# A change to a kernel

A Trainium2 kernel in raw Bass. Each change is traced through the code before it is run; then its result is given, and at the end why.

## The inputs

From the reference program:

~~~python
kernel_name = 'mk_conv_seq_d1_conv_nhwc768_a81cee'
_drawn_inputs = setup_inputs
def setup_inputs(seed: int = 0):
    np.random.seed(seed)
    _w = jnp.asarray
    def _rec_inputs():
        import jax
        import jax.numpy as jnp
        _gk = jax.random.key(seed)
        x = -4.65e-05 + 0.9999 * jax.random.normal(jax.random.fold_in(_gk, 1), (4, 128, 128, 768), jnp.float32)
        return x
    x = _rec_inputs()
    def _L0_conv_setup():
        import jax, jax.numpy as jnp
        import numpy as np
        B, H, W, C = (4, 128, 128, 768)
        NUM_BLOCKS = 8
        BLOCK = C // NUM_BLOCKS
        HSF = 1
        SCALE = 0.02
        LAMBD = 0.01
        HARD_FRAC = 1.0
        def softshrink(v, lambd):
            return jnp.where(v > lambd, v - lambd, jnp.where(v < -lambd, v + lambd, 0.0))
        key = jax.random.key(seed)
        ks = jax.random.split(key, 5)
        return {'x': jax.random.normal(ks[0], (B, H, W, C), dtype=jnp.float32), 'w1': SCALE * jax.random.normal(ks[1], (2, NUM_BLOCKS, BLOCK, BLOCK * HSF), dtype=jnp.float32), 'b1': SCALE * jax.random.normal(ks[2], (2, NUM_BLOCKS, BLOCK * HSF), dtype=jnp.float32), 'w2': SCALE * jax.random.normal(ks[3], (2, NUM_BLOCKS, BLOCK * HSF, BLOCK), dtype=jnp.float32), 'b2': SCALE * jax.random.normal(ks[4], (2, NUM_BLOCKS, BLOCK), dtype=jnp.float32)}
    _L0_conv_all = _L0_conv_setup()
    _L0_conv_in = {k: v for k, v in _L0_conv_all.items() if k in ('w1', 'b1', 'w2', 'b2', )}
    del _L0_conv_all
    return {
        "x": x,
        "L0_conv_w1": _L0_conv_in["w1"],
        "L0_conv_b1": _L0_conv_in["b1"],
        "L0_conv_w2": _L0_conv_in["w2"],
        "L0_conv_b2": _L0_conv_in["b2"],
    }
def setup_inputs(seed=0):
    import zlib
    import numpy as np
    out = dict(_drawn_inputs(seed))
    spreads = {}
    factors = {'L0_conv_b1': 8.0}
    for name, (base, spread) in spreads.items():
        noise = np.random.default_rng([zlib.crc32(name.encode()), seed]).standard_normal(out[name].shape)
        drawn = base * np.exp(spread * noise) if base else spread * noise
        out[name] = jnp.asarray(drawn.astype(out[name].dtype))
    for name, factor in factors.items():
        out[name] = (out[name] * factor).astype(out[name].dtype)
    return out
~~~

## The kernel

This version passes the check below. Parts that the changes do not touch are left out, as marked.

~~~python
from contextlib import ExitStack
import concourse.bass as bass
from concourse import mybir
ACT = mybir.ActivationFunctionType
ALU = mybir.AluOpType
F32 = mybir.dt.float32
F32R = mybir.dt.float32r
B, H, W, C = 4, 128, 128, 768
NB = 8
CB = C // NB
LAMBD = 0.01
HC = H // 2 + 1
HS = H // 2 - 1
HALF = 64
KW = W // 2 + 1
PAIRS = 2
STEPS = B * NB // PAIRS
BIG = 128
SMALL = 2 * CB - BIG
CUT = BIG - CB
CG = 4
LINE_SIZES = [CG] * 22 + [3, 2, 2, 1]
LINE_GROUPS = [(sum(LINE_SIZES[:i]), n) for i, n in enumerate(LINE_SIZES)]
NG = len(LINE_GROUPS)
assert sum(LINE_SIZES) == CB and NG % 2 == 0
RING = 5
# ... lines 27 to 42 stand in the diff
NU = len(GROUP_PAIRS)
EDGES = 1
PARTS = [(u, h) for u in range(NU) for h in range(-(-len(GROUP_PAIRS[u]) // 2))]
NP = len(PARTS)
LATE = 12
FOLD_ROWS = 10
FOLDS = -(-HALF // FOLD_ROWS)
# ... lines 50 to 55 stand in the diff
PIECES = HALF // LOAD_ROWS
STORES = 2 * len(STORE_AFTER)
COLS = {}
_at = 0
for _name, _n in (("fwd_w", W), ("fwd_w_odd", W), ("fwd_h", H), ("inv_h", H), ("inv_w_even", W), ("inv_w_odd", W),
                  ("merge_even", H), ("merge_odd", H)):
    COLS[_name] = (_at, _at + _n)
    _at += _n
TABLE = _at
FWD = 2 * W
MIX = {}
_at = 0
for _name, _n in (("w1_small_small", 2 * SMALL), ("w1_big", 2 * CB), ("w2_big", 2 * CB), ("w1_small_big", BIG),
                  ("w2_small", 2 * CB), ("b1", 2), ("b2", 2 * CB)):
    MIX[_name] = (_at, _at + _n)
    _at += _n
MIXED = _at
# ... lines 73 to 116 left out
def mixing_layout(w1, b1, w2, b2):
    import numpy as np
    w1, b1, w2, b2 = (np.asarray(a, dtype=np.float32) for a in (w1, b1, w2, b2))
    out = np.zeros((NB, 128, MIXED), np.float32)
    def part(name):
        a, b = MIX[name]
        return out[:, :, a:b]
    for name, w in (("w1_big", w1), ("w2_big", w2)):
# ... lines 125 to 127 left out
    for lo in (0, SMALL):
        rows = slice(lo, lo + SMALL)
        o = part("w1_small_big")
        o[:, rows, 0:CB], o[:, rows, CB:] = w1[1][:, CUT:], w1[0][:, CUT:, 0:CUT]
        o = part("w2_small")
        o[:, rows, 0:CB], o[:, rows, CB:] = w2[1][:, CUT:], w2[0][:, CUT:]
        part("w1_small_small")[:, rows, rows] = w1[0][:, CUT:, CUT:]
        part("b1")[:, rows, 1] = b1[1][:, CUT:]
# ... lines 136 to 138 left out
def build(nc, x, mix, table, out):
    with ExitStack() as ctx:
        def sb(name, shape, dt=F32):
# ... lines 142 to 168 stand in the diff
        cleared = sem("cleared")
        x_loaded = [[sem(f"x_loaded{p}_{i}") for i in range(PIECES)] for p in range(PAIRS)]
        stored = [sem(f"stored{p}") for p in range(PAIRS)]
# ... lines 172 to 180 left out
        line_done = sem("line_done")
        line_act = sem("line_act")
        line_dve = sem("line_dve")
# ... lines 184 to 202 left out
        shrunk = sem("shrunk")
        merge_done = sem("merge_done")
# ... lines 205 to 227 stand in the diff
        Z_BANK, BIG_BANK, SMALL_BANK, OUT_BANK = 0, 1, 3, 4
        E_BANK = OUT_BANK + 1
        ROW0_BANK = 4
        def line_bank(stage, g):
            return (g + ROW0_BANK + 1) % 8 if stage == 0 else g % 8
        def row_bank(g):
# ... lines 234 to 249 stand in the diff
            c, n = LINE_GROUPS[g]
            return ring[g % RING][:, 0:n, 0:127], xs[p][:, 1:128, c:c + n].rearrange("p h c -> p c h")
        def pack_moves(g, a=0, b=128):
            c, n = LINE_GROUPS[g]
            return ring[g % RING][:, 0:n, a:b], ydg[:, a:b, c:c + n].rearrange("p k c -> p c k")
        def spectrum(kw):
            if kw in (0, KW - 1):
                return yedge, (0 if kw == 0 else 2)
            return ydg, 2 * kw
        def evens(u):
            return [a for a, _ in GROUP_PAIRS[u]]
        def odds(u):
            return [b for _, b in GROUP_PAIRS[u] if b is not None]
# ... lines 263 to 276 left out
        def out_banks(u, h):
            bank = OUT_BANK + 2 * out_set(u, h)
            return slice(bank, bank + 2)
        def set_before(u, h):
            return max([part_at(*o) for o in PARTS[:part_at(u, h) - 1] if out_set(*o) == out_set(u, h)], default=0)
        def small_rows(u):
            return BIG if odds(u) else SMALL
        def odd_rows(g):
            return max(HG * g, 1), min(HG * g + HG, H // 2)
        def mirror(t, a, b):
            return t[:, H - a:H - b:-1, :]
        with nc.Block() as block:
            @block.sync
            def _(sp):
                sp.dma_start(tab[:, 0:FWD], table[:, 0:FWD]).then_inc(fwd_loaded, 16)
                def load_x(n, b, p):
                    src = x[bass.ds(b, 1), :, :, bass.ds(n * CB, CB)].rearrange("o h w c -> (o w) h c")
                    for i in range(PIECES):
                        a, e = i * LOAD_ROWS, (i + 1) * LOAD_ROWS
                        for lo, hi in ((a, e + (e == HALF)), (H + 1 - e, H + 1 - max(a, 1))):
                            sp.dma_start(xs[p][:, lo:hi, :], src[:, lo:hi, :]).then_inc(x_loaded[p][i], 16)
                def load_weights(n):
                    sp.dma_start(wts[:], mix[bass.ds(n, 1)].rearrange("o p c -> (o p) c")).then_inc(weights_loaded, 16)
                load_x(0, 0, 0)
                sp.dma_start(tab[:, FWD:TABLE], table[:, FWD:TABLE]).then_inc(table_loaded, 16)
                load_weights(0)
                load_x(0, 1, 1)
                def step(t, last):
                    for p in range(PAIRS):
                        q = t * PAIRS + p
                        if p == PAIRS - 1 and not last:
                            sp.wait_ge(shrunk, NP * q + NP)
                            load_weights((q + 1) // B)
                        b = q % B
                        dst = out[bass.ds(b, 1), :, :, bass.ds(q // B * CB, CB)].rearrange("o h w c -> (o w) h c")
# ... lines 312 to 318 stand in the diff
                            a = e
                        sp.wait_ge(stored[p], (t + 1) * 16 * STORES)
                        if not last:
                            load_x((q + PAIRS) // B, (q + PAIRS) % B, p)
                with sp.Fori(0, STEPS - 1) as t:
                    step(t, False)
                step(STEPS - 1, True)
            @block.tensor
# ... lines 327 to 332 stand in the diff
                    for g in range(NG):
                        bank = line_bank(0, g)
# ... lines 335 to 341 stand in the diff
                        pe.wait_ge(line_pack_sems[who], PACKED_A[who] * q + upto(packer_a, g, who))
                        for j in range(LINE_GROUPS[g][1]):
                            o = ps[:, bank, j * 128:(j + 1) * 128]
                            slot = ring[g % RING][:, j, :]
                            pe.matmul(o[0:HALF], slot[:, 0:HALF], mat("fwd_w"), start=True, stop=True)
                            mm = pe.matmul(o[HALF:127], slot[:, HALF:127], mat("fwd_w_odd"), start=True, stop=True)
                        mm.then_inc(line_done, 1)
# ... lines 349 to 355 stand in the diff
                            pe.wait_ge(tail_packed, RING * q + g + 1)
                        for j in range(LINE_GROUPS[g][1]):
# ... lines 358 to 366 stand in the diff
                    if h == 0 and u in (1, 2):
                        pe.wait_ge(zbig_ready, NP * q + part_at(u - 1, 0))
# ... lines 369 to 373 left out
                    for k, kw in enumerate([a for a, _ in pairs] + [b for _, b in pairs if b is not None]):
                        t, s = spectrum(kw)
                        mm = pe.matmul(ps[:, z_bank(u, h), k * H:(k + 1) * H],
                                       t[:, s:s + 2, :].rearrange("p k c -> p (k c)")[:, 0:BIG], mat("fwd_h"),
                                       start=True, stop=True)
                    mm.then_inc(zbig_done, 1)
                def fwd_small(q, u):
                    if u > 1:
                        pe.wait_ge(zbig_ready, NP * q + last_part(u))
                    for k, pair in enumerate(GROUP_PAIRS[u]):
                        for i, kw in enumerate(pair):
                            if kw is not None:
                                t, s = spectrum(kw)
                                mm = pe.matmul(ps[i * SMALL:(i + 1) * SMALL, z_bank(u, "small"), k * H:(k + 1) * H],
                                               t[:, s + 1, CUT:CB], mat("fwd_h"), start=True, stop=True)
                    mm.then_inc(zsmall_done, 1)
                def mix1_whole(q, u):
# ... lines 391 to 394 left out
                    n = len(evens(u)) * H
                    for i in range(halves(u)):
                        cols = slice(i * n, (i + 1) * n)
                        o = ps[:, BIG_BANK + i, 0:n]
# ... lines 399 to 404 left out
                    for i in range(halves(u)):
                        cols = slice(i * n, (i + 1) * n)
                        mm = pe.matmul(ps[:, BIG_BANK + i, 0:n], w1_parts(w1hi)[1], zlo[:, cols], start=False, stop=False)
                    mm.then_inc(split_read, 1)
                    r = small_rows(u)
                    o = ps[0:r, SMALL_BANK, 0:n]
                    hi, lo = (w1_parts(w)[0][0:r, 0:r] for w in (w1hi, w1lo))
# ... lines 412 to 415 left out
                def mix1_columns(q, u):
                    n = len(evens(u)) * H
                    for i in range(halves(u)):
                        mm = pe.matmul(ps[i * SMALL:(i + 1) * SMALL, SMALL_BANK, 0:n],
                                       mix_part("w1_big")[:, BIG:2 * CB], zbig[u % 2][:, i * n:(i + 1) * n],
                                       start=False, stop=True)
                    mm.then_inc(small_mixed, 1)
                def mix1_rows(q, u):
                    n = len(evens(u)) * H
                    hi, lo = w1_parts(w1hi)[2], w1_parts(w1lo)[2]
                    zh, zl = zsmall_hi[u % 2], zsmall_lo[u % 2]
                    for w, z, stop in ((lo, zh, False), (hi, zh, False), (hi, zl, True)):
                        for i in range(halves(u)):
                            half = slice(i * SMALL, (i + 1) * SMALL)
                            mm = pe.matmul(ps[:, BIG_BANK + i, 0:n], w[half], z[half, 0:n], start=False, stop=stop)
                    mm.then_inc(big_mixed, 1)
                def mix2_outputs(u, h):
                    for k in range(len(part_pairs(u, h))):
                        for i in range(halves(u)):
                            yield (ps[:, out_banks(u, h).start + i, k * 2 * CB:(k + 1) * 2 * CB], 2 * h + k, i, k == 0)
                def mix2_whole(q, u):
                    pe.wait_ge(hbig_ready, NU * q + u + 1)
                    n = len(evens(u))
                    for h in range(-(-n // 2)):
                        if set_before(u, h):
                            pe.wait_ge(bias_done, NP * q + set_before(u, h))
                        for o, pair, i, first in mix2_outputs(u, h):
                            k = i * n + pair
                            mm = pe.matmul(o, hbig[:, k * H:(k + 1) * H], mix_part("w2_big"),
                                           start=first, stop=False, skip_group_check=True)
                    mm.then_inc(hbig_read, 1)
                def mix2_rows(q, u):
                    pe.wait_ge(hsmall_ready, NU * q + u + 1)
                    for h in range(-(-len(evens(u)) // 2)):
                        for o, pair, i, _ in mix2_outputs(u, h):
                            half = slice(i * SMALL, (i + 1) * SMALL)
                            mm = pe.matmul(o, hsmall[half, pair * H:(pair + 1) * H], mix_part("w2_small")[half],
                                           start=False, stop=True, skip_group_check=True)
                        mm.then_inc(mix2_done, 1)
                def merge(q):
                    pe.wait_ge(shrunk, NP * q + part_at(EDGES, 0))
                    pe.wait_ge(bias_done, NP * q + part_at(NU - 3, 0))
                    o = ps[:, E_BANK, 0:2 * CB].rearrange("p (k c) -> p k c", k=2)
                    pe.matmul(o, mat("merge_even"), edge[:, :, 0:CB], start=True, stop=False)
                    pe.matmul(o, mat("merge_odd"), edge[:, :, CB:2 * CB], start=False, stop=True).then_inc(merge_done, 1)
                def keep_warm(q, n):
# ... lines 462 to 490 stand in the diff
                    for p in range(PAIRS):
# ... lines 492 to 498 stand in the diff
                            if it == 1 and p == 0:
                                pe.wait_ge(signs_set, t + 1)
# ... lines 501 to 524 left out
                        inverse_lines(q)
                        first_rows(q)
                        for g in range(1, NF):
                            rows(q, g)
            @block.scalar
            def _(act):
                def pack_lines(q, p, g):
                    if g >= RING:
                        act.wait_ge(line_done, lines_before(q, 0, g - RING) + 1)
                    act.copy(*line_pack_moves(p, g)).then_inc(line_packed_act, 1)
# ... lines 535 to 551 stand in the diff
                    act.wait_ge(row0_copied, q + 1)
                    act.dma_start(ydg[127:128, :, :], row0[:]).then_inc(row0_moved, 16)
                    act.dma_start(yedge[127:128, 0:4:2, :],
                                  row0[0:2]).then_inc(row0_moved, 16)
                def early_pack(q, g):
                    act.wait_ge(shrunk, NP * q + last_part(NU - 3))
# ... lines 558 to 563 stand in the diff
                    dst = zbig[u % 2][:, 0:m * n].rearrange("p (i n) -> p i n", i=m)[:, :, 2 * h * H:2 * h * H + k]
                    act.copy(dst, ps[:, z_bank(u, h), 0:m * k].rearrange("p (i n) -> p i n", i=m)).then_inc(zbig_ready, 1)
                def round_big(q, u):
# ... lines 567 to 569 left out
                    n = halves(u) * len(evens(u)) * H
                    act.copy(zhi[:, 0:n], zbig[u % 2][:, 0:n]).then_inc(zhi_ready, 1)
                def round_small(q, u):
# ... lines 573 to 575 left out
                    n, r = len(GROUP_PAIRS[u]) * H, small_rows(u)
                    act.copy(zsmall_hi[u % 2][0:r, 0:n],
                             ps[0:r, z_bank(u, "small"), 0:n]).then_inc(zsmall_hi_ready, 1)
                def relu(q, u):
                    n, r, m = len(evens(u)) * H, small_rows(u), halves(u)
# ... lines 581 to 584 left out
                    act.activation(hbig[:, 0:m * n].rearrange("p (i n) -> p i n", i=m),
                                   ps[:, BIG_BANK:BIG_BANK + m, 0:n], ACT.Relu, bias=b1[:, 0:1]).then_inc(hbig_ready, 1)
# ... lines 587 to 589 left out
                    act.activation(hsmall[0:r, 0:n], ps[0:r, SMALL_BANK, 0:n], ACT.Relu,
                                   bias=b1[0:r, 1:2]).then_inc(hsmall_ready, 1)
                def step(t, last):
# ... lines 593 to 599 stand in the diff
                            w = wts[CB:BIG, a:b].rearrange("p (i c) -> p i c", i=2)[:, :, 0:CB]
                            act.mul(w, w, -1.0)
                            a = MIX["w1_small_big"][0]
                            w = wts[:, a:a + 2 * BIG].rearrange("p (i c) -> p i c", i=2)[:, :, 0:CB]
# ... lines 604 to 610 stand in the diff
                                for h in range(2):
                                    if (it, h) in PARTS:
# ... lines 613 to 621 left out
                        act.copy(ydg[:, 0:2, :].rearrange("p k c -> p (k c)"),
                                 ps[:, E_BANK, 0:2 * CB]).then_inc(merged, 1)
                        for g in range(2, RING):
# ... lines 625 to 631 stand in the diff
                            for g in range(RING):
                                pack_lines(q + 1, 1 - p, g)
                act.wait_ge(cleared, 1)
# ... lines 635 to 640 stand in the diff
            @block.vector
            def _(dve):
                def fold(q, p, i):
                    a, b = fold_rows(i)
                    xp, xm = xs[p][:, a:b, :], mirror(xs[p], a, b)
                    if i == FOLDS - 1:
                        edges = xs[p][:, 0:HALF + 1:HALF, :]
                        dve.tensor_tensor(edges, edges, edges, ALU.add)
                    dve.tensor_tensor(xp, xp, xm, ALU.add).then_inc(pair_sums, 1)
                    dve.wait_ge(pair_sums, FOLDS * q + i + 1)
                    dve.scalar_tensor_tensor(xm, xm, -2.0, xp, ALU.mult, ALU.add).then_inc(pairs_folded, 1)
                def pack_lines(q, p, g):
                    dve.wait_ge(line_done, lines_before(q, 0, g - RING) + 1)
                    dve.tensor_copy(*line_pack_moves(p, g)).then_inc(line_packed_dve, 1)
# ... lines 655 to 682 stand in the diff
                    n = halves(u) * len(evens(u)) * H
                    dve.tensor_tensor(zlo[:, 0:n], zbig[u % 2][:, 0:n], zhi[:, 0:n], ALU.subtract).then_inc(zlo_ready, 1)
                    n, r = len(GROUP_PAIRS[u]) * H, small_rows(u)
                    dve.wait_ge(zsmall_hi_ready, NU * q + u + 1)
                    dve.tensor_tensor(zsmall_lo[u % 2][0:r, 0:n], ps[0:r, z_bank(u, "small"), 0:n],
                                      zsmall_hi[u % 2][0:r, 0:n], ALU.subtract).then_inc(zsmall_ready, 1)
                def shrink(q, u, h):
                    pairs, m = part_pairs(u, h), halves(u)
                    ne, at = len(pairs), part_at(u, h)
                    n = m * ne * 2 * CB
                    v, c = biased[at % 2][:, 0:n], clamped[:, 0:n]
                    def parts(t):
                        return t.rearrange("p (i k c) -> p i k c", i=m, c=2 * CB)
                    d = ps[:, out_banks(u, h), 0:ne * 2 * CB][:, 0:m].rearrange("p i (k c) -> p i k c", c=2 * CB)
                    b2 = mix_part("b2").rearrange("p (i k c) -> p i k c", i=1, k=1).broadcast_to([128, m, ne, 2 * CB])
                    dve.wait_ge(mix2_done, NP * q + at)
# ... lines 699 to 705 stand in the diff
                    dve.wait_ge(clamp_done, NP * q + at)
                    first = 0
                    if (u, h) == (EDGES, 0):
                        dve.tensor_tensor(edge[:], parts(v)[:, :, 0, :], parts(c)[:, :, 0, :], ALU.subtract)
                        first = 1
                    lo = 2 * pairs[first][0]
                    dst = ydg[:, lo:lo + 2 * m * (ne - first), :].rearrange("p (k i r) c -> p i k (r c)", i=m, r=2)
                    dve.tensor_tensor(dst, parts(v)[:, :, first:ne, :], parts(c)[:, :, first:ne, :],
                                      ALU.subtract).then_inc(shrunk, 1)
                def add_halves(q, p, g):
                    a, b = odd_rows(g)
                    xm = mirror(xs[p], a, b)
                    u, v = (ps[:, row_bank(g) + i, 0:HG * CB].rearrange("p (h c) -> p h c", c=CB) for i in (0, 1))
# ... lines 719 to 738 stand in the diff
                        dve.wait_ge(x_loaded[p][piece], times * 32)
                def fold_in(q, t, p, it):
                    for i in FOLD_IN[it]:
# ... lines 742 to 748 stand in the diff
                    remainder(q, 0)
                    remainder(q, 1)
                def step(t, last):
                    for p in range(PAIRS):
                        q = t * PAIRS + p
                        fold_next = not (last and p == PAIRS - 1)
# ... lines 755 to 763 left out
                                fold_in(q, t, p, it)
                        dve.wait_ge(merged, q + 1)
# ... lines 766 to 802 stand in the diff
    import numpy as np
    import concourse.bacc as bacc
# ... lines 805 to 809 left out
    args = [nc.dram_tensor(f"in_{name}", a.shape, mybir.dt.from_np(a.dtype), kind="ExternalInput").ap()
            for name, a in arrays.items()]
    out = nc.dram_tensor("out", (B, H, W, C), F32, kind="ExternalOutput").ap()
# ... lines 813 to 815 left out
~~~

## The check

Each version is built for the chip and then run in the instruction-level simulator with its race detector on. The run must end, and the outputs must be finite and agree with the reference within bounds. A version can fail by a data race, a semaphore race, a deadlock, NaN or inf, wrong values, a read of memory that it has not written, or a refusal by the build. The simulator fills memory that was never written with NaN and refuses most reads of bytes that still belong to an earlier tile.

## Change 1, to the kernel above

~~~diff
--- before.py
+++ after.py
@@ -27,16 +27,19 @@
 def packer_a(g):
     return "act" if g < RING + 2 or g % 3 == 2 else "dve"
 def packer_h(g):
-    return "act" if g < RING or g % 3 == 2 else "dve"
-def mover(stage, g):
-    if stage == 0 and g < 4:
+    if g < RING or g in (10, 16, 22):
         return "act"
-    return "dve" if g % 2 else "act"
+    return "dve" if g % 2 else "pool"
+def mover(g):
+    return "dve" if g >= 4 and g % 2 else "act"
 def upto(owner, g, who):
     return sum(owner(i) == who for i in range(g + 1))
 PACKED_A = {who: upto(packer_a, NG - 1, who) for who in ("act", "dve")}
-PACKED_H = {who: upto(packer_h, NG - 1, who) for who in ("act", "dve")}
-MOVED = {who: [upto(lambda g, s=s: mover(s, g), NG - 1, who) for s in (0, 1)] for who in ("act", "dve")}
+PACKED_H = {who: upto(packer_h, NG - 1, who) for who in ("act", "dve", "pool")}
+MOVED = {who: upto(mover, NG - 1, who) for who in ("act", "dve")}
+UNITS = [(g, g + 1) for g in range(0, 22, 2)] + [(g,) for g in range(22, NG)]
+NUNITS = len(UNITS)
+UNIT_OF = {g: i for i, unit in enumerate(UNITS) for g in unit}
 GROUP_PAIRS = ([[(6, 7), (8, 9), (10, 11), (12, 13)], [(0, 64), (14, 15), (16, 17), (18, 19)]]
                + [[(k + i, k + i + 1) for i in range(0, 8, 2)] for k in range(20, 60, 8)]
                + [[(60, 61), (62, 63)], [(2, 3), (4, 5)], [(1, None)]])
@@ -50,6 +53,10 @@
 FOLD_IN = {1: (0, 1, 2), 2: (3,), 3: (4,), 4: (5,), 5: (6,)}
 HG = 5
 NF = HC // HG
+PLAIN = 4
+HEAD = HG * PLAIN
+TAIL = H - HEAD
+POOL_MINUS = (5, 7, 9, 11)
 FIRST_LINES = 22
 STORE_AFTER = (1, 3, 5, 7, 9, 11, 12)
 LOAD_ROWS = 16
@@ -142,27 +149,42 @@
             return ctx.enter_context(nc.sbuf_tensor(name, shape, dt))
         def sem(name):
             return ctx.enter_context(nc.semaphore(name))
+        def base():
+            return -(-nc.sbuf_base // 32) * 32
+        def over(name, shape, dt, at, words):
+            return nc.alloc_sbuf_tensor_at(name, shape, dt, offset=at + 4 * words)
+        area = base()
+        sb("area", [128, TAIL * CB])
+        ylo = over("ylo", [128, TAIL, CB], F32R, area, 0)
+        ucopy = over("ucopy", [128, TAIL, CB], F32, area, 0)
+        zbig = [over(f"zbig{j}", [128, 8 * H], F32, area, 8 * H * j) for j in range(2)]
+        zhi = over("zhi", [128, 8 * H], F32R, area, 16 * H)
+        zlo = over("zlo", [128, 8 * H], F32R, area, 24 * H)
+        zsmall_hi = [over(f"zsmall_hi{j}", [128, 4 * H], F32R, area, (32 + 4 * j) * H) for j in range(2)]
+        zsmall_lo = [over(f"zsmall_lo{j}", [128, 4 * H], F32R, area, (40 + 4 * j) * H) for j in range(2)]
+        hbig = over("hbig", [128, 8 * H], F32, area, 48 * H)
+        hsmall = over("hsmall", [128, 4 * H], F32, area, 56 * H)
+        biased = [over(f"biased{j}", [128, 8 * CB], F32, area, 60 * H + 8 * CB * j) for j in range(2)]
+        clamped = over("clamped", [128, 8 * CB], F32, area, 60 * H + 16 * CB)
+        edge = over("edge", [128, 2, 2 * CB], F32, area, 60 * H + 24 * CB)
+        assert 60 * H + 28 * CB == TAIL * CB
+        tab_at = base()
         tab = sb("tab", [128, TABLE])
+        odd_lo = over("odd_lo", [128, W], F32R, tab_at, COLS["inv_w_odd"][0])
+        odd_hi = sb("odd_hi", [128, W], F32R)
+        even_hi = sb("even_hi", [128, W], F32R)
+        even_lo = sb("even_lo", [128, W], F32R)
         xs = [sb(f"x{p}", [W, H, CB]) for p in range(PAIRS)]
+        y_at = base()
         ydg = sb("ydg", [128, 128, CB])
+        yhi = over("yhi", [128, 128, CB], F32R, y_at, 0)
         yedge = sb("yedge", [128, 4, CB])
         row0 = sb("row0", [128, CB])
+        ring = [sb(f"ring{j}", [128, CG, 128]) for j in range(RING)]
+        w1hi = sb("w1hi", [128, 3 * BIG], F32R)
+        wts_at = base()
         wts = sb("wts", [128, MIXED])
-        zbig = [sb(f"zbig{j}", [128, 8 * H]) for j in range(2)]
-        zhi = sb("zhi", [128, 8 * H], F32R)
-        zlo = sb("zlo", [128, 8 * H], F32R)
-        zsmall_hi = [sb(f"zsmall_hi{j}", [128, 4 * H], F32R) for j in range(2)]
-        zsmall_lo = [sb(f"zsmall_lo{j}", [128, 4 * H], F32R) for j in range(2)]
-        w1hi = sb("w1hi", [128, 3 * BIG], F32R)
-        w1lo = sb("w1lo", [128, 3 * BIG], F32R)
-        hbig = sb("hbig", [128, 8 * H])
-        hsmall = sb("hsmall", [128, 4 * H])
-        shrink_or_v = sb("shrink_or_v", [128, 3 * 4 * 2 * CB])
-        biased = [shrink_or_v[:, j * 8 * CB:(j + 1) * 8 * CB] for j in range(2)]
-        clamped = shrink_or_v[:, 16 * CB:24 * CB]
-        ucopy = [shrink_or_v[:, j * HG * CB:(j + 1) * HG * CB].rearrange("p (h c) -> p h c", c=CB) for j in range(4)]
-        edge = sb("edge", [128, 2, 2 * CB])
-        ring = [sb(f"ring{j}", [128, CG, 128]) for j in range(RING)]
+        w1lo = over("w1lo", [128, MIXED], F32R, wts_at, 0)
         ps = ctx.enter_context(nc.psum_tensor("ps", [128, 8, 512], F32))
         fwd_loaded = sem("fwd_loaded")
         table_loaded = sem("table_loaded")
@@ -205,23 +227,31 @@
         merged = sem("merged")
         packed_act = sem("packed_act")
         packed_dve = sem("packed_dve")
+        packed_pool = sem("packed_pool")
         tail_packed = sem("tail_packed")
         u_done = sem("u_done")
         v_done = sem("v_done")
         uv_ready = sem("uv_ready")
-        plus_ready = sem("plus_ready")
-        y_ready = sem("y_ready")
+        y_plus = sem("y_plus")
+        batch_ready = [sem(f"batch_ready{i}") for i in range(len(STORE_AFTER))]
+        inv_hi_ready = sem("inv_hi_ready")
+        inv_lo_ready = sem("inv_lo_ready")
+        head_moved = sem("head_moved")
+        hi_moved = sem("hi_moved")
+        lo_moved = sem("lo_moved")
         line_pack_sems = {"act": line_packed_act, "dve": line_packed_dve}
-        pack_sems = {"act": packed_act, "dve": packed_dve}
+        pack_sems = {"act": packed_act, "dve": packed_dve, "pool": packed_pool}
         line_sems = {"act": line_act, "dve": line_dve}
         def mat(name):
             a, b = COLS[name]
             return tab[:, a:b]
         def w1_parts(t):
+            if t is w1lo:
+                return tuple(t[:, a:a + BIG] for a in (MIX[n][0] for n in ("w1_small_small", "w1_big", "w1_small_big")))
             return t[:, 0:BIG], t[:, BIG:2 * BIG], t[:, 2 * BIG:3 * BIG]
         def w1_sources():
             a, b = MIX["w1_small_small"][0], MIX["w1_small_big"][0]
-            return (wts[:, a:a + 2 * BIG], slice(0, 2 * BIG)), (wts[:, b:b + BIG], slice(2 * BIG, 3 * BIG))
+            return ((slice(a, a + 2 * BIG), slice(0, 2 * BIG)), (slice(b, b + BIG), slice(2 * BIG, 3 * BIG)))
         def mix_part(name):
             a, b = MIX[name]
             return wts[:, a:b]
@@ -234,16 +264,33 @@
             return 2 * ((g + 1) % 4)
         def lines_before(q, stage, g):
             return 2 * NG * q + stage * NG + g
-        def moved_count(q, stage, g, who):
-            return sum(MOVED[who]) * q + (MOVED[who][0] if stage else 0) + upto(lambda i: mover(stage, i), g, who)
-        def wait_moved(engine, q, stage, g):
-            who = mover(stage, g)
-            engine.wait_ge(line_sems[who], moved_count(q, stage, g, who))
-        def line_moves(stage, g):
+        def moved_count(q, g, who):
+            return MOVED[who] * q + upto(mover, g, who)
+        def wait_moved(engine, q, g):
+            who = mover(g)
+            engine.wait_ge(line_sems[who], moved_count(q, g, who))
+        def batch_of(g):
+            return next(i for i, last in enumerate(STORE_AFTER) if g <= last)
+        def batch_part(g):
+            return 2 if g == NF - 1 else 1
+        def wait_batch(engine, q, g):
+            engine.wait_ge(batch_ready[batch_of(g)], 2 * q + 4)
+        def wait_unit(engine, q, g):
+            engine.wait_ge(head_moved, NUNITS * q + UNIT_OF[g] + 1)
+            engine.wait_ge(lo_moved, NUNITS * q + UNIT_OF[g] + 1)
+        def line_moves(g):
             c, n = LINE_GROUPS[g]
-            rows = 127 if stage == 0 else 128
-            return (ydg[0:rows, :, c:c + n],
-                    ps[0:rows, line_bank(stage, g), 0:n * 128].rearrange("p (c k) -> p k c", c=n))
+            return (ydg[0:127, :, c:c + n],
+                    ps[0:127, line_bank(0, g), 0:n * 128].rearrange("p (c k) -> p k c", c=n))
+        def unit_parts(i):
+            unit = UNITS[i]
+            c, n = LINE_GROUPS[unit[0]]
+            bank, n = line_bank(1, unit[0]), n * len(unit)
+            d = ps[:, bank:bank + len(unit), 0:n * 128 // len(unit)].rearrange("p b (c k) -> p k (b c)", k=128)
+            return slice(c, c + n), d[:, 0:HEAD], d[:, HEAD:H]
+        def ucopy_of(g):
+            a, b = odd_rows(g)
+            return ydg[:, a:b, :] if g < PLAIN else ucopy[:, a - HEAD:b - HEAD, :]
         def fold_rows(i):
             return max(FOLD_ROWS * i, 1), min(FOLD_ROWS * i + FOLD_ROWS, HALF)
         def line_pack_moves(p, g):
@@ -312,7 +359,7 @@
                         a = 0
                         for g in STORE_AFTER:
                             e = HG * (g + 1)
-                            sp.wait_ge(y_ready, NF * q + NF + g + 1)
+                            wait_batch(sp, q, g)
                             sp.dma_start(dst[:, a:e, :], xs[p][:, a:e, :]).then_inc(stored[p], 16)
                             lo, hi = H - min(e, H // 2) + 1, H - max(a, 1) + 1
                             sp.dma_start(dst[:, lo:hi, :], xs[p][:, lo:hi, :]).then_inc(stored[p], 16)
@@ -327,6 +374,7 @@
             def _(pe):
                 def forward_lines(q, p):
                     pe.wait_ge(uv_ready, NF * q + NF - 3)
+                    pe.wait_ge(y_plus, NF * q + PLAIN)
                     pe.wait_ge(pairs_folded, FOLDS * (q + 1))
                     pe.matmul(ps[:, ROW0_BANK, 0:CB], mat("fwd_w"), xs[p][:, 0, :],
                               start=True, stop=True).then_inc(row0_done, 1)
@@ -335,7 +383,7 @@
                         if g == 7:
                             pe.wait_ge(row0_copied, q + 1)
                         elif g > 7:
-                            wait_moved(pe, q, 0, g - 8)
+                            wait_moved(pe, q, g - 8)
                         elif g % 2:
                             pe.wait_ge(uv_ready, NF * q + NF - 3 + (g + 1) // 2)
                         who = packer_a(g)
@@ -349,7 +397,7 @@
                 def inverse_lines(q):
                     for g in range(NG):
                         if g >= 8:
-                            wait_moved(pe, q, 1, g - 8)
+                            wait_unit(pe, q, g - 8)
                         who = packer_h(g)
                         pe.wait_ge(pack_sems[who], PACKED_H[who] * q + upto(packer_h, g, who))
                         if g < RING:
@@ -358,9 +406,9 @@
                             mm = pe.matmul(ps[:, line_bank(1, g), j * 128:(j + 1) * 128], ring[g % RING][:, j, :],
                                            mat("inv_h"), start=True, stop=True)
                         mm.then_inc(line_done, 1)
-                def lines_moved(q, stage, g=NG - 1):
+                def lines_moved(q):
                     for who in ("act", "dve"):
-                        pe.wait_ge(line_sems[who], moved_count(q, stage, g, who))
+                        pe.wait_ge(line_sems[who], moved_count(q, NG - 1, who))
                 def fwd_big(q, u, h):
                     if u == EDGES and h == 0:
                         pe.wait_ge(edges_copied, q + 1)
@@ -462,29 +510,35 @@
                     pe.wait_ge(zsmall_ready, NU * q + NU)
                     for i in range(n):
                         pe.matmul(ps[:, Z_BANK, 0:H], mat("inv_h"), mat("fwd_h"), start=True, stop=True)
+                def split_rows(o, hi, lo, a, b, cols):
+                    yh, yl = yhi[:, a:b, cols], ylo[:, a - HEAD:b - HEAD, cols]
+                    pe.matmul(o, lo, yh, start=True, stop=False)
+                    pe.matmul(o, hi, yh, start=False, stop=False)
+                    return pe.matmul(o, hi, yl, start=False, stop=True)
+                def odd_part(q, g, cols):
+                    a, b = odd_rows(g)
+                    o = ps[:, row_bank(g) + 1, 0:(b - a) * CB].rearrange("p (h c) -> p h c", c=CB)[:, :, cols]
+                    return split_rows(o, odd_hi[:], odd_lo[:], HC + a - 1, HC + b - 1, cols)
+                def even_part(q, g, cols):
+                    o = ps[:, row_bank(g), 0:HG * CB].rearrange("p (h c) -> p h c", c=CB)[:, :, cols]
+                    a, b = HG * g, HG * g + HG
+                    if g < PLAIN:
+                        return pe.matmul(o, mat("inv_w_even"), ydg[:, a:b, cols], start=True, stop=True)
+                    return split_rows(o, even_hi[:], even_lo[:], a, b, cols)
                 def rows(q, g):
-                    bank = row_bank(g)
                     if g >= 4:
                         pe.wait_ge(uv_ready, NF * q + NF + g - 3)
-                    a, b = odd_rows(g)
-                    pe.matmul(ps[:, bank + 1, 0:(b - a) * CB], mat("inv_w_odd"),
-                              ydg[:, HC + a - 1:HC + b - 1, :].rearrange("p h c -> p (h c)"),
-                              start=True, stop=True).then_inc(v_done, 1)
-                    pe.matmul(ps[:, bank, 0:HG * CB], mat("inv_w_even"),
-                              ydg[:, HG * g:HG * g + HG, :].rearrange("p h c -> p (h c)"),
-                              start=True, stop=True).then_inc(u_done, 1)
+                    odd_part(q, g, slice(0, CB)).then_inc(v_done, 1)
+                    even_part(q, g, slice(0, CB)).then_inc(u_done, 1)
                 def first_rows(q):
-                    a, b = odd_rows(0)
                     c = LINE_GROUPS[FIRST_LINES][0]
-                    v, u = (ps[:, row_bank(0) + i, 0:n * CB].rearrange("p (h c) -> p h c", c=CB)
-                            for i, n in ((1, b - a), (0, HG)))
-                    yv, yu = ydg[:, HC + a - 1:HC + b - 1, :], ydg[:, 0:HG, :]
-                    lines_moved(q, 1, FIRST_LINES - 1)
-                    pe.matmul(v[:, :, 0:c], mat("inv_w_odd"), yv[:, :, 0:c], start=True, stop=True)
-                    pe.matmul(u[:, :, 0:c], mat("inv_w_even"), yu[:, :, 0:c], start=True, stop=True)
-                    lines_moved(q, 1)
-                    pe.matmul(v[:, :, c:CB], mat("inv_w_odd"), yv[:, :, c:CB], start=True, stop=True).then_inc(v_done, 1)
-                    pe.matmul(u[:, :, c:CB], mat("inv_w_even"), yu[:, :, c:CB], start=True, stop=True).then_inc(u_done, 1)
+                    wait_unit(pe, q, FIRST_LINES - 1)
+                    pe.wait_ge(inv_lo_ready, 1)
+                    odd_part(q, 0, slice(0, c))
+                    even_part(q, 0, slice(0, c))
+                    wait_unit(pe, q, NG - 1)
+                    odd_part(q, 0, slice(c, CB)).then_inc(v_done, 1)
+                    even_part(q, 0, slice(c, CB)).then_inc(u_done, 1)
                 pe.wait_ge(fwd_loaded, 16)
                 pe.wait_ge(cleared, 1)
                 with pe.Fori(0, STEPS) as t:
@@ -492,7 +546,7 @@
                         q = t * PAIRS + p
                         forward_lines(q, p)
                         pe.wait_ge(table_loaded, 16)
-                        lines_moved(q, 0)
+                        lines_moved(q)
                         pe.wait_ge(row0_moved, 32 * (q + 1))
                         for it in range(NU):
                             fwd_big(q, it, 0)
@@ -535,17 +589,24 @@
                 def pack(q, g):
                     act.wait_ge(line_done, lines_before(q, 1, g - RING) + 1)
                     act.copy(*pack_moves(g)).then_inc(packed_act, 1)
-                def lines(q, p, stage):
+                def lines(q, p):
                     for g in range(NG):
-                        if mover(stage, g) == "act":
-                            act.wait_ge(line_done, lines_before(q, stage, g) + 1)
-                            act.copy(*line_moves(stage, g)).then_inc(line_act, 1)
-                        n = g + (RING if stage else RING)
-                        if n < NG and (packer_h if stage else packer_a)(n) == "act":
-                            if stage:
-                                pack(q, n)
-                            else:
-                                pack_lines(q, p, n)
+                        if mover(g) == "act":
+                            act.wait_ge(line_done, lines_before(q, 0, g) + 1)
+                            act.copy(*line_moves(g)).then_inc(line_act, 1)
+                        n = g + RING
+                        if n < NG and packer_a(n) == "act":
+                            pack_lines(q, p, n)
+                def inverse_lines(q):
+                    for g in range(NG):
+                        n = g + RING
+                        if n < NG and packer_h(n) == "act":
+                            pack(q, n)
+                        if g == UNITS[UNIT_OF[g]][-1]:
+                            cols, head, tail = unit_parts(UNIT_OF[g])
+                            act.wait_ge(line_done, lines_before(q, 1, g) + 1)
+                            act.copy(yhi[:, HEAD:H, cols], tail).then_inc(hi_moved, 1)
+                            act.copy(ydg[:, 0:HEAD, cols], head).then_inc(head_moved, 1)
                 def move_row0(q):
                     act.wait_ge(row0_done, q + 1)
                     act.copy(row0[:], ps[:, ROW0_BANK, 0:CB]).then_inc(row0_copied, 1)
@@ -558,6 +619,9 @@
                     act.copy(*pack_moves(g, LATE, 128)).then_inc(packed_act, 1)
                 def copy_big(q, u, h):
                     act.wait_ge(zbig_done, NP * q + part_at(u, h))
+                    if u == 0 and h == 0:
+                        act.wait_ge(y_plus, NF * q + NF)
+                        wait_batch(act, q - 1, POOL_MINUS[-1])
                     if u >= 2:
                         act.wait_ge(big_mixed, NU * q + u - 1)
                     k, n, m = len(part_pairs(u, h)) * H, len(evens(u)) * H, halves(u)
@@ -593,7 +657,7 @@
                     for p in range(PAIRS):
                         q = t * PAIRS + p
                         move_row0(q)
-                        lines(q, p, 0)
+                        lines(q, p)
                         if p == 0:
                             act.wait_ge(weights_loaded, (t + 1) * 16)
                             a, b = MIX["w1_big"][0], MIX["w2_big"][1]
@@ -604,7 +668,7 @@
                             act.mul(w, w, -1.0).then_inc(signs_set, 1)
                             act.wait_ge(signs_set, t + 1)
                             for w, to in w1_sources():
-                                mm = act.copy(w1hi[:, to], w)
+                                mm = act.copy(w1hi[:, to], wts[:, w])
                             mm.then_inc(w1hi_ready, 1)
                         for it in range(NU + 1):
                             if it < NU:
@@ -625,7 +689,7 @@
                             early_pack(q, g)
                         act.wait_ge(merged, q + 1)
                         act.wait_ge(shrunk, NP * q + NP)
-                        lines(q, p, 1)
+                        inverse_lines(q)
                         if not (last and p == PAIRS - 1):
                             act.wait_ge(pairs_folded, FOLDS * (q + 2))
                             act.wait_ge(line_done, lines_before(q + 1, 0, 0))
@@ -635,6 +699,9 @@
                 act.wait_ge(pairs_folded, FOLDS)
                 for g in range(RING):
                     pack_lines(0, 0, g)
+                act.wait_ge(table_loaded, 16)
+                act.copy(odd_hi[:], mat("inv_w_odd"))
+                act.copy(even_hi[:], mat("inv_w_even")).then_inc(inv_hi_ready, 1)
                 with act.Fori(0, STEPS - 1) as t:
                     step(t, False)
                 step(STEPS - 1, True)
@@ -655,28 +722,33 @@
                 def pack(q, g):
                     dve.wait_ge(line_done, lines_before(q, 1, g - RING) + 1)
                     dve.tensor_copy(*pack_moves(g)).then_inc(packed_dve, 1)
-                def lines(q, p, stage):
+                def lines(q, p):
                     for g in range(NG):
-                        if mover(stage, g) == "dve":
-                            dve.wait_ge(line_done, lines_before(q, stage, g) + 1)
-                            dve.tensor_copy(*line_moves(stage, g)).then_inc(line_dve, 1)
-                        if stage == 0:
-                            n = g + RING
-                            if n < NG and packer_a(n) == "dve":
-                                pack_lines(q, p, n)
-                        else:
-                            n = g + RING
-                            if n < NG and packer_h(n) == "dve":
-                                pack(q, n)
+                        if mover(g) == "dve":
+                            dve.wait_ge(line_done, lines_before(q, 0, g) + 1)
+                            dve.tensor_copy(*line_moves(g)).then_inc(line_dve, 1)
+                        n = g + RING
+                        if n < NG and packer_a(n) == "dve":
+                            pack_lines(q, p, n)
+                def inverse_lines(q):
+                    for g in range(NG):
+                        n = g + RING
+                        if n < NG and packer_h(n) == "dve":
+                            pack(q, n)
+                        if g == UNITS[UNIT_OF[g]][-1]:
+                            cols, _, tail = unit_parts(UNIT_OF[g])
+                            dve.wait_ge(hi_moved, NUNITS * q + UNIT_OF[g] + 1)
+                            dve.tensor_tensor(ylo[:, :, cols], tail, yhi[:, HEAD:H, cols],
+                                              ALU.subtract).then_inc(lo_moved, 1)
                 def copy_edges(q):
                     for who in ("act", "dve"):
-                        dve.wait_ge(line_sems[who], moved_count(q, 0, NG - 1, who))
+                        dve.wait_ge(line_sems[who], moved_count(q, NG - 1, who))
                     dve.tensor_copy(yedge[0:HALF, 0:4:2, :], ydg[0:HALF, 0:2, :])
                     dve.tensor_copy(yedge[HALF:127, 1:4:2, :], ydg[HALF:127, 0:2, :]).then_inc(edges_copied, 1)
                 def split_weights(t):
                     dve.wait_ge(w1hi_ready, t + 1)
                     for w, to in w1_sources():
-                        mm = dve.tensor_tensor(w1lo[:, to], w, w1hi[:, to], ALU.subtract)
+                        mm = dve.tensor_tensor(w1lo[:, w], wts[:, w], w1hi[:, to], ALU.subtract)
                     mm.then_inc(w1lo_ready, 1)
                 def remainder(q, u):
                     dve.wait_ge(zhi_ready, NU * q + u + 1)
@@ -699,7 +771,7 @@
                     if at > 1:
                         dve.wait_ge(shrunk, NP * q + at - 1)
                     else:
-                        dve.wait_ge(y_ready, NF * q + NF)
+                        dve.wait_ge(y_plus, NF * q + NF)
                     dve.tensor_tensor(parts(v), d, b2, ALU.add).then_inc(bias_done, 1)
                     dve.wait_ge(bias_done, NP * q + at)
                     dve.tensor_scalar(c, v, LAMBD, -LAMBD, ALU.min, ALU.max).then_inc(clamp_done, 1)
@@ -719,20 +791,18 @@
                     dve.wait_ge(v_done, NF * q + g + 1)
                     dve.scalar_tensor_tensor(xm, xm, 0.5, v[:, 0:b - a, :], ALU.mult, ALU.add)
                     dve.wait_ge(u_done, NF * q + g + 1)
-                    if g >= 4:
-                        dve.wait_ge(y_ready, NF * q + NF + g - 3)
                     lo = a - HG * g
                     for h in (0, HALF):
                         if HG * g <= h < HG * g + HG:
                             dve.scalar_tensor_tensor(xs[p][:, h, :], xs[p][:, h, :], 0.5, u[:, h - HG * g, :],
                                                      ALU.mult, ALU.add)
-                    dve.scalar_tensor_tensor(ucopy[g % 4][:, 0:b - a, :], xs[p][:, a:b, :], 0.5, u[:, lo:lo + b - a, :],
+                    dve.scalar_tensor_tensor(ucopy_of(g), xs[p][:, a:b, :], 0.5, u[:, lo:lo + b - a, :],
                                              ALU.mult, ALU.add).then_inc(uv_ready, 1)
                 def subtract(q, p, g):
                     a, b = odd_rows(g)
                     xm = mirror(xs[p], a, b)
-                    dve.wait_ge(plus_ready, NF * q + g + 1)
-                    dve.tensor_tensor(xm, ucopy[g % 4][:, 0:b - a, :], xm, ALU.subtract).then_inc(y_ready, 1)
+                    dve.wait_ge(y_plus, NF * q + NF + g + 1)
+                    dve.tensor_tensor(xm, ucopy_of(g), xm, ALU.subtract).then_inc(batch_ready[batch_of(g)], batch_part(g))
                 def wait_loaded(p, times, i):
                     a, b = fold_rows(i)
                     for piece in range(a // LOAD_ROWS, (b - 1) // LOAD_ROWS + 1):
@@ -742,7 +812,7 @@
                         wait_loaded(1 - p, t + 1 + p, i)
                         fold(q + 1, 1 - p, i)
                 def to_mixing(q, t, p):
-                    lines(q, p, 0)
+                    lines(q, p)
                     copy_edges(q)
                     if p == 0:
                         split_weights(t)
@@ -766,37 +836,59 @@
                         dve.wait_ge(shrunk, NP * q + NP)
                         for g in range(RING):
                             dve.tensor_copy(*pack_moves(g, 0, LATE)).then_inc(tail_packed, 1)
-                        lines(q, p, 1)
+                        inverse_lines(q)
                         for g in range(NF + 2):
                             if g < NF:
                                 add_halves(q, p, g)
-                            if g >= 2:
+                            if g >= 2 and g - 2 not in POOL_MINUS:
                                 subtract(q, p, g - 2)
                         if fold_next:
                             to_mixing(q + 1, t + p, 1 - p)
                 dve.memset(yedge[:], 0.0).then_inc(cleared, 1)
                 dve.memset(clamped[0:1, 0:1], 0.0).then_inc(uv_ready, NF)
-                dve.memset(clamped[0:1, 1:2], 0.0).then_inc(y_ready, NF)
+                dve.memset(clamped[0:1, 1:2], 0.0).then_inc(y_plus, NF)
+                for i, ready in enumerate(batch_ready):
+                    dve.memset(clamped[0:1, 2 + i:3 + i], 0.0).then_inc(ready, 2)
                 dve.wait_ge(uv_ready, NF)
-                dve.wait_ge(y_ready, NF)
+                dve.wait_ge(y_plus, NF)
+                for ready in batch_ready:
+                    dve.wait_ge(ready, 2)
                 dve.wait_ge(cleared, 1)
                 for i in range(FOLDS):
                     wait_loaded(0, 1, i)
                     fold(0, 0, i)
                 to_mixing(0, 0, 0)
+                dve.wait_ge(inv_hi_ready, 1)
+                dve.tensor_tensor(odd_lo[:], mat("inv_w_odd"), odd_hi[:], ALU.subtract)
+                dve.tensor_tensor(even_lo[:], mat("inv_w_even"), even_hi[:], ALU.subtract).then_inc(inv_lo_ready, 1)
                 with dve.Fori(0, STEPS - 1) as t:
                     step(t, False)
                 step(STEPS - 1, True)
             @block.gpsimd
             def _(pool):
+                def pack(q, g):
+                    pool.wait_ge(cleared, 1)
+                    pool.wait_ge(line_done, lines_before(q, 1, g - RING) + 1)
+                    pool.tensor_copy(*pack_moves(g)).then_inc(packed_pool, 1)
+                def add(q, p, g):
+                    a, b = odd_rows(g)
+                    pool.wait_ge(uv_ready, NF * q + NF + g + 1)
+                    pool.tensor_tensor(xs[p][:, a:b, :], ucopy_of(g), mirror(xs[p], a, b), ALU.add).then_inc(y_plus, 1)
+                def subtract(q, p, g):
+                    a, b = odd_rows(g)
+                    xm = mirror(xs[p], a, b)
+                    pool.wait_ge(y_plus, NF * q + NF + g + 1)
+                    pool.tensor_tensor(xm, ucopy_of(g), xm, ALU.subtract).then_inc(batch_ready[batch_of(g)], 1)
                 def step(t):
                     for p in range(PAIRS):
                         q = t * PAIRS + p
+                        for g in range(RING, NG):
+                            if packer_h(g) == "pool":
+                                pack(q, g)
                         for g in range(NF):
-                            a, b = odd_rows(g)
-                            pool.wait_ge(uv_ready, NF * q + NF + g + 1)
-                            pool.tensor_tensor(xs[p][:, a:b, :], ucopy[g % 4][:, 0:b - a, :], mirror(xs[p], a, b),
-                                               ALU.add).then_inc(plus_ready, 1)
+                            add(q, p, g)
+                            if g in POOL_MINUS:
+                                subtract(q, p, g)
                 with pool.Fori(0, STEPS) as t:
                     step(t)
 def kernel(x, L0_conv_w1, L0_conv_b1, L0_conv_w2, L0_conv_b2):
~~~

### Trace

**1. Hunks, in order.**
- Packers: `packer_h` adds "pool"; `mover` covers stage 0 only; `UNITS` pairs groups 0–21 and leaves 22–25 single.
- Constants: HEAD = 20, TAIL = 108.
- SBUF: `area` carries `ylo`, `ucopy` and all mixing buffers; `yhi` over `ydg`, `odd_lo` over a column block of `tab`, `w1lo` over `wts`.
- Semaphores: `y_plus`, seven `batch_ready`, `hi_moved`, `lo_moved`, `head_moved`, `inv_hi_ready`, `inv_lo_ready`, `packed_pool`.
- SP waits on batches. PE uses three-product row matmuls and unit waits.
- ACT and DVE split each inverse unit. Pool packs, adds and does subtracts 5, 7, 9, 11.

**2. Space.** New sum in bytes: area 41472, tab 4096, three split tables 1536, xs 98304, ydg 49152, yedge 1536, row0 384, ring 10240, w1hi 1536, wts 4104 padded to 4128. Total 212384. The old list also sums to 212384, under about 208 KiB. Inside the area, 60·128 + 28·96 = 10368 = 108·96, as the assert states. It fits.

**3. `w1lo` over `wts`.** Do in-place writes destroy something still needed? Offsets: w1_small_small 0, w1_big 128, w2_big 320, w1_small_big 512. The overwritten ranges are 0:256 and 512:640. `mix1_columns` reads w1_big[BIG:192], which is 256:320, untouched. `w1_parts(w1lo)` returns 0:128, 128:256, 512:640, matching the hi order. The DVE write waits `w1hi_ready`, after the sign flips. The reload waits `shrunk` for the whole second image, which follows every mix1. Closed.

**4. `odd_lo` over the table.** ACT waits `table_loaded`, copies both hi tables and increments `inv_hi_ready`; DVE waits it and subtracts in place at equal addresses. Who still reads the plain odd table? `odd_part` uses only `odd_hi` and `odd_lo`; `even_part` uses the intact plain even table for g < 4. PE waits `inv_lo_ready` before the first use, and DVE raises it before its loop. Closed.

**5. Pool packs.** Pool takes 6, 8, 12, 14, 18, 20, 24 (7), DVE the odd ones from 5 to 25 (11), ACT 0–4, 10, 16, 22 (8): 26 in all. Pool g = 6 waits line 1 of the inverse stage; PE's lines 0–4 wait `tail_packed`, which DVE raises after `merged` and all `shrunk`. The source bytes are therefore ready. Source and destination are both SBUF, legal for GpSimd.

**6. Inverse units.** Unit 0 covers g = 0, 1, banks 0 and 1, columns 0:8. `(b c)` merges: bank step 512 = 4·128. Unit 10 is banks 4, 5, columns 80:88; unit 14 is bank 1, column 95. PE line 8 waits unit 0, whose ACT part needs only line 1, so no cycle forms. `first_rows` writes banks 2, 3, last held by lines 18, 19 (unit 9); it waits unit 10. The second half waits unit 14, before rows 2 and 3 reuse banks 6, 7, 0, 1. Closed.

**7. Reads inside a unit.** ACT runs `act.copy(yhi[:, HEAD:H, cols], tail).then_inc(hi_moved, 1)` and then copies `head`. DVE waits `hi_moved`, then reads `tail` of the same banks. Can ACT's head read and DVE's tail read overlap? Nothing orders them; `head_moved` is waited only by PE. The Trainium skill's PSUM page says ACT-read against VectorE-read on one bank and quadrant raises PSUM_COLLISION on hardware, disjoint columns included. As memory accesses these are two reads of disjoint columns, so no value depends on their order. Whether the simulator's detector counts read against read is not settled by the printed lines. This stays open.

**8. Row operands.** g = 0 odd: yhi rows 65:69, ylo rows 45:49. g = 4 even: yhi 20:25, ylo 0:5. g = 12: odd rows 124:128, ylo 104:108; even rows 60:65. All are written by the unit moves. Each split group is start, middle, stop in one bank. The second `first_rows` group at columns 88:96 clears bits only after the first group has finished, and data stays. VectorE has one PSUM input in the `ylo` subtraction. Closed.

**9. `ucopy` lifetimes.** For g < 4 it lies in ydg rows 1:20, written after `u_done` of the same g. For g ≥ 4 it fills area rows 0:44, while odd rows of `ylo` start at 45. Both are safe from pending PE reads. Next image: PE waits `y_plus` ≥ 13q + 4 (adds 0–3 finished) and `uv_ready` ≥ 13q + 10; DVE issues subtracts 0–3 before add_halves(9), so the head rows are free.

**10. Area reuse by mixing.** ACT's first zbig copy waits `y_plus` 13q + 13 and `batch_ready[5]` ≥ 2q + 2. Pool subtracts 5, 7, 9 precede 11 in Pool's FIFO. DVE subtract(12) reads area words 3840:4224, overlapping `zsmall_hi[0]` at 4096. ACT writes that after PE's spectrum work, which waits DVE's later `line_dve`; the Trainium skill calls the DVE queue strict FIFO. Closed.

**11. Batch counts.** Batches 0–5 get two increments of one; batch 6 gets 2 from g = 12. Initial 2, wait 2q + 4: at q = 0 it is 4, at q = 31 it is 66. Batch 2 mixes DVE (4) and Pool (5), but both are needed to reach the value. DVE cannot reach its increment of the next image first: `copy_big` and `shrink` wait `y_plus` from add(12), which follows Pool's subtracts. The SP store therefore sees finished rows, mirror rows included, since each subtract waits its own add.

**12. Numbers.** lo·yh + hi·yh + hi·yl omits only lo·yl, a second-order term. Every F32R operand is written through an F32R name: yhi by ACT, ylo by DVE, tables by both. No stale bytes are read.

**13. Weighing.** Counts, overlays and waits close. The one open place is step 7: overlapping ACT and DVE reads of one PSUM bank, which would be reported as a bank conflict if reads against reads are checked. The riskiest overlay is `ucopy` against next-image `zbig`, closed by `wait_batch(act, q - 1, POOL_MINUS[-1])`. The forecast leans to a pass, with a bank conflict as the main alternative.

Verdict before the run: it passes the check (chance of passing: 66 in 100).

### Result

The version failed with a data race.

~~~text
PsumBankConflict: PSUM bank conflict (core 0): DVE READ(ps) and the earlier Activation READ(ps) both use PSUM bank 0, partitions 0-31, and nothing orders them: the earlier instruction is Activation instruction #102 and engine DVE is only synchronized with Activation instructions through #101.
Prior Instruction I-3332 : ACT TensorCopy out=[dt.float32@ydg_set:[[12288, 128], [96, 20], [1, 8]]] in=[dt.float32@ps_set:[[4096, 128], [1, 20], [128, 8]]]  update:S[head_moved]++1
Current Instruction I-4829 : DVE TensorTensor wait:S[hi_moved]>=R[DVE_tmp_4826] out=[dt.float32r@ylo_49_set:[[10368, 128], [96, 108], [1, 8]]] in=[dt.float32@ps_set+20:[[4096, 128], [1, 108], [128, 8]], dt.float32r@yhi_66_set+1920:[[12288, 128], [96, 108], [1, 8]]] op=AluOpType.subtract  update:S[lo_moved]++1
~~~

## Trying a fix

Step 7 already found this fault. Activation #102 is the head copy with `head_moved`, while the DVE subtract waits only `hi_moved` from the tail copy #101; both read PSUM bank 0, partitions 0-31. A repair can make DVE's awaited signal follow both copies. Swapping the two ACT copies does that for every unit.

~~~diff
--- before.py
+++ after.py
@@ -606,6 +606,6 @@
                             cols, head, tail = unit_parts(UNIT_OF[g])
                             act.wait_ge(line_done, lines_before(q, 1, g) + 1)
+                            act.copy(ydg[:, 0:HEAD, cols], head).then_inc(head_moved, 1)
                             act.copy(yhi[:, HEAD:H, cols], tail).then_inc(hi_moved, 1)
-                            act.copy(ydg[:, 0:HEAD, cols], head).then_inc(head_moved, 1)
                 def move_row0(q):
                     act.wait_ge(row0_done, q + 1)
~~~

The tail copy is now ACT's last read of a unit, so `hi_moved` orders DVE's subtract after both copies, and PE still waits `head_moved` and `lo_moved` before it reuses a bank. No count, address or space total changes, and ACT's copies wait for nothing that DVE produces later, so no cycle forms. The remaining risk is a second fault behind the first, in the overlays, the mixed batch counts or the numbers. Chance of passing: 82 in 100.

The patched version passed the check.

The patched version passed, and with it went the bank conflict of every inverse unit; it was not run on a chip. The patch cures the fault: `hi_moved` now follows both ACT reads. It gives up the overlap of the head copy with DVE's subtract in a unit, and it leaves the `head_moved` wait in `wait_unit` implied by `lo_moved`. The split of the work between ACT and DVE stays.

## Why change 1 failed

The deciding rule is on the Trainium skill's PSUM page, which step 7 cites: a ScalarE read against a VectorE read counts as a collision like any other pair of engines. The run shows that the check holds to it.

Before the change one engine, chosen by `mover(stage, g)`, moved each inverse group whole, so ACT and DVE never shared a group's bank.

A chip could be harmed as well. By the page, such reads, when they overlap in time, raise `PSUM_COLLISION` and mostly return wrong data.

The trace in hindsight. Step 7 reached the place and the missing order, then left it: "Whether the simulator's detector counts read against read is not settled by the printed lines. This stays open." Its sentence that "no value depends on their order" judged the accesses as plain memory reads, although the page it cited says colliding reads mostly return wrong data. That page was enough to call the pair a fault on a chip, whatever the simulator's detector counts.

Step 13 then outweighed this one open fault with the closed counts and said pass. Step 6 tested the banks only against PE's rewrites, not between the two readers.

Step 10 names only `zsmall_hi[0]` under area words 3840:4224. The words 3840:4096 belong to `zlo`, which DVE itself writes, in `remainder`, after its own wait for `line_dve` in `copy_edges`, which covers subtract(12). The space total of 212384, the packers 8 + 11 + 7 and the batch waits 4 and 66 hold. The patched version passed with only the two ACT copies exchanged.

To carry over. When a change lets two of TensorE, ScalarE and VectorE use one PSUM bank in the same 32-partition quadrant, check that a wait puts the second engine's accesses after the last access of the first, reads and disjoint columns included.
